# A change to a kernel

A Trainium2 kernel in Tile for eight cores. Each change is traced through the code before it is run; then its result is given, and at the end why.

## The inputs

From the reference program:

~~~python
kernel_name = 'mk_seq_postln_d1_jaxref_r4_0ec9a3'
~~~

The reference program's inputs, by name, type and shape, before any split over the cores:

~~~text
L0_attn_hidden_states: bfloat16 [4, 1024, 512]
L0_attn_Wq: bfloat16 [512, 512]
L0_attn_Wk: bfloat16 [512, 512]
L0_attn_Wv: bfloat16 [512, 512]
L0_attn_Wo: bfloat16 [512, 512]
L0_attn_learnable_bias: bfloat16 [32, 256]
L0_attn_softmax_offset: bfloat16 [32]
L0_ffn_weight: bfloat16 [512, 512]
L0_ffn_bias: bfloat16 [512]
~~~

## The kernel

This version passes the check below.

~~~python
import numpy as np
import ml_dtypes
import concourse.bass as bass
import concourse.tile as tile
from concourse import mybir
F32 = mybir.dt.float32
BF = mybir.dt.bfloat16
U32 = mybir.dt.uint32
ACT = mybir.ActivationFunctionType
ALU = mybir.AluOpType
AX = mybir.AxisListType
GROUPS = [list(range(8))]
S = 1024
D = 512
H = 16
HD = 16
NT = 4
S_BUFS, O_BUFS, M_BUFS = 3, 1, 1
def input_shard_spec():
    return {
        "L0_attn_hidden_states": (("core_a", "core_b"), None, None),
        "L0_attn_Wq": ("hbm", None),
        "L0_attn_Wk": ("hbm", None),
        "L0_attn_Wv": ("hbm", None),
        "L0_attn_learnable_bias": ("hbm", None),
        "L0_attn_softmax_offset": ("hbm",),
        "L0_ffn_weight": (("core_a", "core_b", "hbm"), None),
    }
def _tables():
    half = HD // 2
    inv = 1.0 / 10000.0 ** (np.arange(half, dtype=np.float32) / half)
    fr = np.outer(np.arange(S, dtype=np.float32), inv.astype(np.float32))
    c, s = np.cos(fr), np.sin(fr)
    p = np.arange(128) % HD
    cos = c[:, p % half].T
    sin = (np.where(p < half, -1.0, 1.0)[None, :] * s[:, p % half]).T
    cs = np.stack([cos, sin], axis=1)
    ident = np.eye(128)
    swap = np.zeros((128, 128))
    swap[np.arange(128), np.arange(128) ^ 8] = 1.0
    mats = np.stack([ident, swap, ident[::-1]], axis=1)
    mask = np.zeros((128, 8, 128))
    for h in range(8):
        mask[16 * h : 16 * h + 16, h, :] = 1.0
    f = lambda a: np.ascontiguousarray(a).astype(ml_dtypes.bfloat16)
    return f(cs), f(mats), f(mask)
def kernel(tc: tile.TileContext, ins: dict, outs: list) -> None:
    nc = tc.nc
    x = ins["L0_attn_hidden_states"]
    wq, wk, wv, wo = (ins["L0_attn_W" + c] for c in "qkvo")
    lb, off = ins["L0_attn_learnable_bias"], ins["L0_attn_softmax_offset"]
    wf, fb = ins["L0_ffn_weight"], ins["L0_ffn_bias"]
    out = outs[0]
    cs_np, mats_np, mask_np = _tables()
    cs_d = nc.inline_tensor(cs_np, name="rope_tab")
    mats_d = nc.inline_tensor(mats_np, name="mats_tab")
    mask_d = nc.inline_tensor(mask_np, name="mask_tab")
    pid = nc.partition_id()
    par = pid % 2
    bat = pid // 2
    from contextlib import ExitStack
    with ExitStack() as ctx:
        cst = ctx.enter_context(tc.sbuf_pool(name="cst", bufs=1))
        wk2 = ctx.enter_context(tc.sbuf_pool(name="wk2", bufs=2))
        ppool = ctx.enter_context(tc.sbuf_pool(name="ppool", bufs=8))
        ps_s = ctx.enter_context(tc.psum_pool(name="ps_s", bufs=S_BUFS))
        ps_o = ctx.enter_context(tc.psum_pool(name="ps_o", bufs=O_BUFS))
        ps_m = ctx.enter_context(tc.psum_pool(name="ps_m", bufs=M_BUFS))
        ROWL = 512
        epad = nc.dram_tensor("epad_d", [H, ROWL], BF)
        def ctile(shape, dt, name):
            return cst.tile(shape, dt, name=name)
        xr = x[0]
        lbt = ctile([H, 256], BF, "lbt")
        nc.scalar.dma_start(out=lbt[:], in_=lb[:, :])
        offb = ctile([128, H], BF, "offb")
        nc.scalar.dma_start(out=offb[:], in_=off[:].unsqueeze(0).to_broadcast([128, H]))
        wkT = ctile([128, 4, 256], BF, "wkT")
        wqT = ctile([128, 4, 256], BF, "wqT")
        wvT = ctile([128, 4, 256], BF, "wvT")
        woT = ctile([128, 4, 512], BF, "woT")
        xT = [ctile([128, 4, 256], BF, f"xT{t}") for t in range(NT)]
        cs = ctile([128, 2, S], BF, "cs")
        mats = ctile([128, 3, 128], BF, "mats")
        mask = ctile([128, 8, 128], BF, "mask")
        ident, swap, flip = mats[:, 0, :], mats[:, 1, :], mats[:, 2, :]
        nc.sync.dma_start_transpose(out=xT[0][:], in_=xr[0:256, :])
        nc.sync.dma_start_transpose(out=wkT[:], in_=wk[:, :])
        nc.scalar.dma_start(out=mats[:], in_=mats_d[:, :, :])
        nc.scalar.dma_start(out=cs[:, :, 0:256], in_=cs_d[:, :, 0:256])
        nc.sync.dma_start_transpose(out=wqT[:], in_=wq[:, :])
        nc.scalar.dma_start(out=mask[:], in_=mask_d[:, :, :])
        nc.sync.dma_start_transpose(out=wvT[:], in_=wv[:, :])
        warm = ctile([128, 512], BF, "warm")
        nc.gpsimd.memset(warm[:], 0.0)
        wps = ps_s.tile([128, 2, 512], F32, name="S")
        for i in range(9):
            nc.tensor.matmul(wps[:, i % 2, :], lhsT=warm[:, 0:128], rhs=warm[:], start=True, stop=True)
        ev = ctile([H, ROWL], BF, "ev")
        nc.vector.memset(ev[:, 0:128], 1.0)
        nc.vector.memset(ev[:, 384:ROWL], 0.0)
        nc.scalar.activation(ev[:, 128:384], lbt[:, ::-1], ACT.Exp)
        expoff = ctile([128, H], F32, "expoff")
        nc.scalar.activation(expoff[:], offb[:], ACT.Exp)
        nc.scalar.dma_start(out=epad[:, :], in_=ev[:])
        eb = ctile([128, H, 384], BF, "eb")
        for h0 in range(0, H, 8):
            base = epad[:, :]
            nc.scalar.dma_start(
                out=eb[:, h0 : h0 + 8, :],
                in_=bass.AP(tensor=base.tensor, offset=base.offset + h0 * ROWL,
                            ap=[[1, 128], [ROWL, 8], [1, 384]]),
            )
        nc.sync.dma_start_transpose(out=xT[1][:], in_=xr[256:512, :])
        nc.sync.dma_start(out=cs[:, :, 256:S], in_=cs_d[:, :, 256:S])
        for t in range(2, NT):
            nc.sync.dma_start_transpose(out=xT[t][:], in_=xr[256 * t : 256 * t + 256, :])
        nc.sync.dma_start_transpose(out=woT[:], in_=wo[:, :])
        wfr = ctile([64, 512], BF, "wfr")
        nc.sync.dma_start(out=wfr[:], in_=wf[:, :])
        fbias = ctile([128, 512], BF, "fbias")
        nc.sync.dma_start(out=fbias[:], in_=fb[:].unsqueeze(0).to_broadcast([128, 512]))
        xq = ctile([128, NT, 512], BF, "xq")
        for t in range(NT):
            src = xr[256 * t : 256 * t + 256, :]
            nc.sync.dma_start(out=xq[:, t, :], in_=src[bass.ds(par * 128, 128), :])
        mhalf = ctile([128, 1], F32, "mhalf")
        nc.vector.memset(mhalf[:], -0.5)
        def quant(src, outt, pool, P):
            am = pool.tile([P, 16], F32, name="q_am")
            nc.vector.tensor_reduce(
                out=am[:], in_=src.rearrange("p (g k) -> p g k", k=32), axis=AX.X,
                op=ALU.max, apply_absolute_value=True,
            )
            nc.vector.tensor_scalar_max(am[:], am[:], 1.1754943508222875e-38)
            sc = pool.tile([P, 16], F32, name="q_sc")
            nc.vector.tensor_scalar(
                out=sc[:].bitcast(U32), in0=am[:].bitcast(U32), scalar1=0x7F800000,
                scalar2=None, op0=ALU.bitwise_and,
            )
            s4 = pool.tile([P, 16], F32, name="q_s4")
            hi = pool.tile([P, 16], F32, name="q_hi")
            lo = pool.tile([P, 16], F32, name="q_lo")
            nc.vector.tensor_scalar_mul(s4[:], sc[:], 0.25)
            nc.vector.tensor_scalar_mul(hi[:], sc[:], 1.5)
            nc.vector.tensor_scalar_mul(lo[:], sc[:], -1.5)
            e = pool.tile([P, 512], F32, name="q_e")
            nc.vector.tensor_scalar(
                out=e[:].bitcast(U32), in0=src.bitcast(U32), scalar1=0x7F800000,
                scalar2=None, op0=ALU.bitwise_and,
            )
            g = lambda ap: ap.rearrange("p (g k) -> p g k", k=32)
            b = lambda ap: ap.unsqueeze(2).to_broadcast([P, 16, 32])
            nc.vector.tensor_tensor(out=g(e[:]), in0=g(e[:]), in1=b(s4[:]), op=ALU.max)
            r = pool.tile([P, 512], F32, name="q_r")
            C = 1.5 * 2.0**22
            nc.vector.scalar_tensor_tensor(out=r[:], in0=e[:], scalar=C, in1=src, op0=ALU.mult, op1=ALU.add)
            nc.vector.scalar_tensor_tensor(out=r[:], in0=e[:], scalar=-C, in1=r[:], op0=ALU.mult, op1=ALU.add)
            nc.vector.tensor_tensor(out=g(r[:]), in0=g(r[:]), in1=b(hi[:]), op=ALU.min)
            nc.vector.tensor_tensor(out=g(outt), in0=g(r[:]), in1=b(lo[:]), op=ALU.max)
        wfT = ctile([128, 8, 4, 64], BF, "wfT")
        def ffn_weight():
            wff = wk2.tile([64, 512], F32, name="x1")
            nc.gpsimd.tensor_copy(wff[:], wfr[:])
            wfq = wk2.tile([64, 512], BF, name="aq")
            quant(wff[:], wfq[:], wk2, 64)
            yield
            wfT_m = ctile([128, 4, 64], BF, "wfT_m")
            pt = ps_m.tile([128, 4, 64], BF, name="misc")
            for k in range(4):
                nc.tensor.transpose(pt[:, k, :], wfq[:, 128 * k : 128 * k + 128], ident[0:64, 0:64])
            nc.vector.tensor_copy(wfT_m[:], pt[:])
            with tc.collective(replica_groups=GROUPS, shared_outs=[wfT[:]], sems=1) as cc:
                (recv,) = cc.sems
                inc = cc.remote_dma_broadcast_einops(
                    wfT[:].rearrange("p s k n -> p s (k n)"),
                    wfT_m[:].rearrange("p k n -> p (k n)"), remote_sem=recv, repeat="R p f -> S p R f")
                cc.wait_inc(recv, inc, acquire=[wfT[:]])
            yield
        kT = [ctile([128, 2, 256], BF, f"kT{t}") for t in range(NT)]
        qm = [ctile([128, 2, 8, 128], BF, f"qm{n}") for n in range(8)]
        for n in range(2, 8):
            nc.gpsimd.memset(qm[n][:], 0.0)
        V = [ctile([128, 2, H, 17], BF, f"V{t}") for t in range(NT)]
        for t in range(NT):
            nc.gpsimd.memset(V[t][:, :, :, 16:17], 1.0)
        def proj(t):
            if t == 0:
                sa = ps_s.tile([128, 2, 512], F32, name="S")
                pss = iter([sa[:, 0, :], sa[:, 1, :]])
            def mps():
                if t == 0:
                    r = next(pss, None)
                    if r is not None:
                        return r
                return ps_m.tile([128, 512], F32, name="misc")[:]
            csv = [cs[:, i : i + 1, 256 * t : 256 * t + 256].to_broadcast([128, 2, 256]) for i in range(2)]
            def project(wT):
                ps = mps()
                for c in range(2):
                    for k in range(4):
                        nc.tensor.matmul(
                            ps[:, 256 * c : 256 * c + 256], lhsT=wT[:, k, 128 * c : 128 * c + 128],
                            rhs=xT[t][:, k, :], start=(k == 0), stop=(k == 3))
                    if c == 0:
                        yield None
                kb = wk2.tile([128, 2, 256], BF, name="kb")
                nc.scalar.copy(kb[:].rearrange("p c r -> p (c r)"), ps)
                if t == 0:
                    nc.tensor.matmul(ps, lhsT=swap, rhs=kb[:].rearrange("p c r -> p (c r)"), start=True, stop=True)
                    sw = ps.rearrange("p (c r) -> p c r", c=2)
                else:
                    sw_t = wk2.tile([128, 2, 256], BF, name="ksw")
                    for g in range(16):
                        q = g ^ 1
                        nc.sync.dma_start(out=sw_t[8 * g : 8 * g + 8], in_=kb[8 * q : 8 * q + 8])
                    sw = sw_t[:]
                yield kb, sw
            def rope(kb, sw, dst):
                m1 = wk2.tile([128, 2, 256], BF, name="m1")
                m2 = wk2.tile([128, 2, 256], BF, name="m2")
                eng = nc.vector if t == 0 else nc.gpsimd
                eng.tensor_tensor(out=m1[:], in0=kb[:], in1=csv[0], op=ALU.mult)
                nc.vector.tensor_tensor(out=m2[:], in0=sw, in1=csv[1], op=ALU.mult)
                nc.vector.tensor_tensor(out=dst, in0=m1[:], in1=m2[:], op=ALU.add)
            for kv in project(wqT):
                if kv is None:
                    yield
            qk_, qs_ = kv
            yield
            for kv in project(wkT):
                if kv is None:
                    yield
            kk_, ks_ = kv
            yield
            qr = wk2.tile([128, 2, 2, 128], BF, name="qr")
            rope(qk_, qs_, qr[:].rearrange("p c a r -> p c (a r)"))
            rope(kk_, ks_, kT[t][:])
            for a in range(2):
                n = 2 * t + a
                nc.vector.tensor_tensor(
                    out=qm[n][:], in0=qr[:, :, a, ::-1].unsqueeze(2).to_broadcast([128, 2, 8, 128]),
                    in1=mask[:].unsqueeze(1).to_broadcast([128, 2, 8, 128]), op=ALU.mult)
            yield
            ps = mps()
            for a in range(2):
                for k in range(4):
                    nc.tensor.matmul(
                        ps[:, 256 * a : 256 * a + 256], lhsT=xT[t][:, k, 128 * a : 128 * a + 128],
                        rhs=wvT[:, k, :], start=(k == 0), stop=(k == 3))
            nc.vector.tensor_copy(
                V[t][:, :, :, 0:16], ps.rearrange("p (a h d) -> p a h d", a=2, d=16))
            yield
        den_all = ctile([128, 8, H], F32, "den_all")
        mine_a = [ctile([128, 2, 2, 128], BF, f"mine_a{t}") for t in range(NT)]
        every_a = [ctile([128, 8, 512], BF, f"every_a{t}") for t in range(NT)]
        LAG = 3
        def tile_units(n):
            units = [(jb, ch) for jb in range(n, -1, -1) for ch in range(2)]
            if n == 7:
                pass
            return units
        def attention():
            pend = []
            Os = {}
            def finish(n):
                O = Os.pop(n)
                t, a = divmod(n, 2)
                dn = den_all[:, n, :]
                nc.vector.tensor_tensor(out=dn, in0=O[:, :, 16], in1=expoff[:], op=ALU.add)
                rc = wk2.tile([128, H], F32, name="rc")
                nc.vector.reciprocal(rc[:], dn)
                attn = wk2.tile([128, 256], BF, name="attn")
                nc.vector.tensor_tensor(
                    out=attn[:].rearrange("p (h d) -> p h d", d=16),
                    in0=O[:, :, 0:16], in1=rc[:].unsqueeze(2).to_broadcast([128, H, 16]), op=ALU.mult)
                pt = ps_m.tile([128, 2, 128], F32, name="misc")
                for k in range(2):
                    nc.tensor.matmul(pt[:, k, :], lhsT=attn[:, 128 * k : 128 * k + 128], rhs=flip,
                                     start=True, stop=True)
                nc.vector.tensor_copy(mine_a[t][:, a], pt[:])
                if a == 1:
                    exchange(t)
            def pv():
                n, jb, ch, P, first, last = pend.pop(0)
                if first and ch == 0:
                    Os[n] = ps_o.tile([128, H, 17], F32, name="O")
                O = Os[n]
                for h in range(8):
                    nc.tensor.matmul(
                        O[:, 8 * ch + h, :], lhsT=P[:, h, :], rhs=V[jb // 2][:, jb % 2, 8 * ch + h, :],
                        start=first and ch == 0 and h == 0, stop=last and ch == 1 and h == 7)
                if last and ch == 1:
                    finish(n)
            for n in range(8):
                us = tile_units(n)
                for i, (jb, ch) in enumerate(us):
                    st = ps_s.tile([128, 2, 512], F32, name="S")
                    for b in range(2):
                        nc.tensor.matmul(
                            st[:, b, :], lhsT=kT[jb // 2][:, ch, 128 * (jb % 2) : 128 * (jb % 2) + 128],
                            rhs=qm[n][:, ch, 4 * b : 4 * b + 4, :].rearrange("p h r -> p (h r)"),
                            start=True, stop=True)
                    P = ppool.tile([128, 8, 128], BF, name="P")
                    nc.scalar.activation(
                        P[:].rearrange("p h r -> p (h r)"), st[:].rearrange("p b c -> p (b c)"), ACT.Exp, scale=0.25)
                    dn = n - jb
                    if dn < 3:
                        nc.vector.tensor_tensor(
                            out=P[:], in0=P[:], in1=eb[:, 8 * ch : 8 * ch + 8, 128 * (2 - dn) : 128 * (2 - dn) + 128],
                            op=ALU.mult)
                    pend.append((n, jb, ch, P, i < 2, i >= len(us) - 2))
                    if len(pend) > LAG:
                        pv()
                    yield n
            while pend:
                pv()
            yield 8
        def exchange(t):
            with tc.collective(replica_groups=GROUPS, shared_outs=[every_a[t][:]], sems=1) as cc:
                (recv,) = cc.sems
                inc = cc.remote_dma_broadcast_einops(
                    every_a[t][:], mine_a[t][:].rearrange("p a c r -> p (a c r)"),
                    remote_sem=recv, repeat="R p f -> S p R f")
                cc.wait_inc(recv, inc, acquire=[every_a[t][:]])
        def layernorm(y, o):
            st = wk2.tile([128, 6], F32, name="bst")
            nc.vector.bn_stats(st[:], y[:])
            mv = wk2.tile([128, 2], F32, name="bmv")
            nc.vector.bn_aggr(mv[:], st[:])
            ve = wk2.tile([128, 1], F32, name="ve")
            nc.gpsimd.tensor_scalar_add(ve[:], mv[:, 1:2], 1e-5)
            rs = wk2.tile([128, 1], F32, name="rs")
            nc.gpsimd.tensor_tensor(out=rs[:], in0=ve[:], in1=mhalf[:], op=ALU.pow)
            nc.vector.tensor_scalar(out=o, in0=y[:], scalar1=mv[:, 0:1], scalar2=rs[:],
                                    op0=ALU.subtract, op1=ALU.mult)
        def post(t):
            attnT = wk2.tile([128, 4, 128], BF, name="attnT")
            nc.vector.tensor_copy(
                attnT[:].rearrange("p (s c) r -> p s (c r)", s=2),
                every_a[t][:].rearrange("p s (a f) -> p (s a) f", a=2)[:, bass.ds(4 * bat + par, 2, 2), :])
            ps = ps_m.tile([128, 512], F32, name="misc")
            for k in range(4):
                nc.tensor.matmul(ps[:], lhsT=attnT[:, k, :], rhs=woT[:, k, :], start=(k == 0), stop=(k == 3))
            y = wk2.tile([128, 512], F32, name="y")
            nc.vector.tensor_tensor(out=y[:], in0=ps[:], in1=xq[:, t, :], op=ALU.add)
            x1 = wk2.tile([128, 512], F32, name="x1")
            layernorm(y, x1[:])
            yield
            z = wk2.tile([128, 512], F32, name="z")
            nc.gpsimd.tensor_tensor(out=z[:], in0=x1[:], in1=fbias[:], op=ALU.add)
            a = wk2.tile([128, 512], BF, name="aq")
            quant(x1[:], a[:], wk2, 128)
            yield
            pt = ps_m.tile([128, 4, 128], BF, name="misc")
            for k in range(4):
                nc.tensor.transpose(pt[:, k, :], a[:, 128 * k : 128 * k + 128], ident)
            aT = wk2.tile([128, 4, 128], BF, name="aT")
            nc.vector.tensor_copy(aT[:], pt[:])
            ps = ps_m.tile([128, 512], F32, name="misc")
            for k in range(4):
                nc.tensor.matmul(ps[:], lhsT=aT[:, k, :], rhs=wfT[:, :, k, :], start=(k == 0), stop=(k == 3))
            y2 = wk2.tile([128, 512], F32, name="y2")
            nc.vector.tensor_tensor(out=y2[:], in0=ps[:], in1=z[:], op=ALU.add)
            yield
            mine = wk2.tile([128, 512], BF, name="mine")
            layernorm(y2, mine[:])
            every = wk2.tile([128, 8, 512], BF, name="every")
            with tc.collective(replica_groups=GROUPS, shared_outs=[every[:]], sems=1) as cc:
                (recv,) = cc.sems
                inc = cc.remote_dma_broadcast_einops(every[:], mine[:], remote_sem=recv, repeat="R p f -> S p R f")
                cc.wait_inc(recv, inc, acquire=[every[:]])
            for b in range(4):
                dst = out[b, 256 * t : 256 * t + 256, :].rearrange("(s p) c -> p s c", s=2)
                eng = nc.sync if b % 2 else nc.scalar
                eng.dma_start(out=dst, in_=every[:, 2 * b : 2 * b + 2, :])
        def drain(g):
            for _ in g:
                pass
        drain(proj(0))
        sides = {0: [proj(1)], 1: [proj(2), ffn_weight(), post(0)], 2: [proj(3), post(1)], 3: [post(2)]}
        nsteps = {0: 5, 1: 11, 2: 9, 3: 4}
        cur, done, cnt, queue = -1, 0, 0, []
        for n in attention():
            t = n // 2
            if t != cur:
                for g in queue:
                    drain(g)
                cur, done, cnt = t, 0, 0
                queue = list(sides.get(t, []))
                continue
            cnt += 1
            total = 8 * t + 6
            want = nsteps[t] * (cnt - LAG - 1) // (total - LAG - 1) if t == 3 else -(-cnt * nsteps[t] // total)
            while done < want and queue:
                if next(queue[0], "end") == "end":
                    queue.pop(0)
                    continue
                done += 1
        drain(post(3))
~~~

## The check

Each version is built for the chip and then run in the instruction-level simulator with its race detector on. The run must end, and the outputs must be finite and agree with the reference within bounds. A version can fail by a data race, a semaphore race, a deadlock, NaN or inf, wrong values, a read of memory that it has not written, or a refusal by the build. The simulator fills memory that was never written with NaN and refuses most reads of bytes that still belong to an earlier tile. Tile gives a tile its slot at its first write; tiles of one tag take their slots in the order in which the code first writes them, while other ready work may be reordered; a deadlock over slots is found when the kernel is built.

## Change 1, to the kernel above

~~~diff
--- before.py
+++ after.py
@@ -31,17 +31,14 @@
     inv = 1.0 / 10000.0 ** (np.arange(half, dtype=np.float32) / half)
     fr = np.outer(np.arange(S, dtype=np.float32), inv.astype(np.float32))
     c, s = np.cos(fr), np.sin(fr)
-    p = np.arange(128) % HD
+    p = np.arange(128)
     cos = c[:, p % half].T
-    sin = (np.where(p < half, -1.0, 1.0)[None, :] * s[:, p % half]).T
+    sin = (np.where(p < 64, 1.0, -1.0)[None, :] * s[:, p % half]).T
     cs = np.stack([cos, sin], axis=1)
     ident = np.eye(128)
-    swap = np.zeros((128, 128))
-    swap[np.arange(128), np.arange(128) ^ 8] = 1.0
-    mats = np.stack([ident, swap, ident[::-1]], axis=1)
+    mats = np.stack([ident, ident[::-1]], axis=1)
     mask = np.zeros((128, 8, 128))
-    for h in range(8):
-        mask[16 * h : 16 * h + 16, h, :] = 1.0
+    mask[p, p % 64 // 8, :] = 1.0
     f = lambda a: np.ascontiguousarray(a).astype(ml_dtypes.bfloat16)
     return f(cs), f(mats), f(mask)
 def kernel(tc: tile.TileContext, ins: dict, outs: list) -> None:
@@ -81,9 +78,9 @@
         woT = ctile([128, 4, 512], BF, "woT")
         xT = [ctile([128, 4, 256], BF, f"xT{t}") for t in range(NT)]
         cs = ctile([128, 2, S], BF, "cs")
-        mats = ctile([128, 3, 128], BF, "mats")
+        mats = ctile([128, 2, 128], BF, "mats")
         mask = ctile([128, 8, 128], BF, "mask")
-        ident, swap, flip = mats[:, 0, :], mats[:, 1, :], mats[:, 2, :]
+        ident, flip = mats[:, 0, :], mats[:, 1, :]
         nc.sync.dma_start_transpose(out=xT[0][:], in_=xr[0:256, :])
         nc.sync.dma_start_transpose(out=wkT[:], in_=wk[:, :])
         nc.scalar.dma_start(out=mats[:], in_=mats_d[:, :, :])
@@ -179,8 +176,6 @@
             yield
         kT = [ctile([128, 2, 256], BF, f"kT{t}") for t in range(NT)]
         qm = [ctile([128, 2, 8, 128], BF, f"qm{n}") for n in range(8)]
-        for n in range(2, 8):
-            nc.gpsimd.memset(qm[n][:], 0.0)
         V = [ctile([128, 2, H, 17], BF, f"V{t}") for t in range(NT)]
         for t in range(NT):
             nc.gpsimd.memset(V[t][:, :, :, 16:17], 1.0)
@@ -200,42 +195,35 @@
                 for c in range(2):
                     for k in range(4):
                         nc.tensor.matmul(
-                            ps[:, 256 * c : 256 * c + 256], lhsT=wT[:, k, 128 * c : 128 * c + 128],
+                            ps[:, 256 * c : 256 * c + 256], lhsT=wT[:, k, 128 * c : 128 * c + 128].rearrange("p (h s r) -> p s h r", s=2, r=8),
                             rhs=xT[t][:, k, :], start=(k == 0), stop=(k == 3))
                     if c == 0:
                         yield None
                 kb = wk2.tile([128, 2, 256], BF, name="kb")
                 nc.scalar.copy(kb[:].rearrange("p c r -> p (c r)"), ps)
-                if t == 0:
-                    nc.tensor.matmul(ps, lhsT=swap, rhs=kb[:].rearrange("p c r -> p (c r)"), start=True, stop=True)
-                    sw = ps.rearrange("p (c r) -> p c r", c=2)
-                else:
-                    sw_t = wk2.tile([128, 2, 256], BF, name="ksw")
-                    for g in range(16):
-                        q = g ^ 1
-                        nc.sync.dma_start(out=sw_t[8 * g : 8 * g + 8], in_=kb[8 * q : 8 * q + 8])
-                    sw = sw_t[:]
-                yield kb, sw
-            def rope(kb, sw, dst):
+                yield kb
+            def rope(kb, dst):
                 m1 = wk2.tile([128, 2, 256], BF, name="m1")
                 m2 = wk2.tile([128, 2, 256], BF, name="m2")
                 eng = nc.vector if t == 0 else nc.gpsimd
                 eng.tensor_tensor(out=m1[:], in0=kb[:], in1=csv[0], op=ALU.mult)
-                nc.vector.tensor_tensor(out=m2[:], in0=sw, in1=csv[1], op=ALU.mult)
+                for lo, hi in ((0, 64), (64, 0)):
+                    nc.vector.tensor_tensor(
+                        out=m2[lo : lo + 64], in0=kb[hi : hi + 64], in1=csv[1][hi : hi + 64], op=ALU.mult)
                 nc.vector.tensor_tensor(out=dst, in0=m1[:], in1=m2[:], op=ALU.add)
             for kv in project(wqT):
                 if kv is None:
                     yield
-            qk_, qs_ = kv
+            qk_ = kv
             yield
             for kv in project(wkT):
                 if kv is None:
                     yield
-            kk_, ks_ = kv
+            kk_ = kv
             yield
             qr = wk2.tile([128, 2, 2, 128], BF, name="qr")
-            rope(qk_, qs_, qr[:].rearrange("p c a r -> p c (a r)"))
-            rope(kk_, ks_, kT[t][:])
+            rope(qk_, qr[:].rearrange("p c a r -> p c (a r)"))
+            rope(kk_, kT[t][:])
             for a in range(2):
                 n = 2 * t + a
                 nc.vector.tensor_tensor(
@@ -372,8 +360,7 @@
                 cc.wait_inc(recv, inc, acquire=[every[:]])
             for b in range(4):
                 dst = out[b, 256 * t : 256 * t + 256, :].rearrange("(s p) c -> p s c", s=2)
-                eng = nc.sync if b % 2 else nc.scalar
-                eng.dma_start(out=dst, in_=every[:, 2 * b : 2 * b + 2, :])
+                nc.sync.dma_start(out=dst, in_=every[:, 2 * b : 2 * b + 2, :])
         def drain(g):
             for _ in g:
                 pass
~~~

### Trace

1. The diff, hunk by hunk.
   - `_tables`: `p` is no longer reduced mod 16, the sine sign is split at 64, `swap` goes, `mats` has two planes, and the mask uses index `p % 64 // 8`.
   - `mats` tile: [128, 2, 128], with `flip` at plane 1.
   - The Pool memsets of `qm[2..7]` are removed.
   - `project`: `lhsT` becomes a permuted view of `wT`. The swap matmul (t = 0) and the 16 DMAs into tag `ksw` (t > 0) go. It yields `kb` alone.
   - `rope`: `m2` is made by two 64-partition multiplies from `kb`.
   - `post`: all four output DMAs go on `nc.sync`.

2. Weight view. `wT[:, k, 128 * c : 128 * c + 128]` splits as (h s r) with s = 2, r = 8, so h = 8. The old column was 16h + 8s + r, and the new order is s, h, r, so output partition m = 64s + 8h + r. m = 0 takes column 0, m = 8 takes column 16 (head 1, low half), m = 63 takes 119, m = 64 takes 8, and m = 127 takes 127. The free steps are 8, 16 and 1 with counts 2, 8 and 8, giving 128 columns, which matches the 128 partitions of `ps`.

3. Is a three-free-dim stationary operand legal? It has partitions in dim 0 and element steps in the later dims. The Trainium skill's SBUF page describes operands as one start address plus step/count pairs of a 4-D layout, with later dims stepping along the partition. Every step stays inside the 1024-element row of `wT`. The base offset is 256k + 128c elements, which is bf16-aligned. Fast weight load cuts 128 columns into four chunks. The chunks here would start at element offsets 0, 64, 8 and 72, which are not evenly spaced. The skill does not say how code generation treats such a pattern, so some risk of a refusal remains; no printed line shows one.

4. Tables. `c[:, p % half]` gives frequency p % 8 = r on every row, as m = 64s + 8h + r requires. `sin` is +s for p < 64 and −s for p ≥ 64. `mask[p, p % 64 // 8, :] = 1.0` parses as (p % 64) // 8, so p = 0 → 0, p = 63 → 7, p = 64 → 0, p = 127 → 7. That is h in the new order, with 16 rows per head.

5. Does the rotation carry the right sign and rows? On the first trip lo = 0, hi = 64: `m2[0:64] = kb[64:128] * csv[1][64:128]`, which is −x2·sin, with x2 at 64 + 8h + r landing on 8h + r. On the second and last trip lo = 64, hi = 0: `m2[64:128] = kb[0:64] * csv[1][0:64]`, which is +x1·sin. Adding `m1 = kb * cos` gives x1·cos − x2·sin and x2·cos + x1·sin. The old table held −sin on the low rows and multiplied the swapped data, which is the same formula.

6. Operands of those multiplies. Both SBUF inputs start at partition `hi`, hence in one quadrant, so the pair is not the differing-quadrant case that the skill's Vector page warns can hang. The output starts at another quadrant (0 or 64), and that page models the output start separately from the inputs, only as a cause of an instruction being held. Shapes are [64, 2, 256] each. `csv[1]` is a broadcast view whose dim 0 is still the 128 partitions, so slicing it leaves the step-0 dim intact. The two writes cover all 128 rows of `m2` before the add reads it, and Tile tracks both on one queue.

7. Who still reads the old layout? `kT[t]` and `qm[n]` are both in the new order, and the score matmul contracts all 128 rows, so one common permutation leaves the sum unchanged. `qm` is masked by the new `mask`. `V` uses `wvT` with no permutation, and `O`, `attn` and `woT` stay in head-times-16 order. No value mismatch is left.

8. Do the removed memsets leave bytes unwritten? For n = 2t + a, `out=qm[n][:]` writes the whole [128, 2, 8, 128], and both inputs broadcast to it. Tile n is written in `proj(t)`, and attention reads `qm[n]` only after that generator is drained at the change of t. Closed.

9. `mats`. `np.stack([ident, ident[::-1]], axis=1)` is [128, 2, 128], equal to the tile. `ident` at plane 0 serves the transposes, including `ident[0:64, 0:64]`, and `flip` at plane 1 serves `finish`. No line still names `swap`, `qs_` or `ks_`.

10. Slots. Each `proj` writes two `kb` tiles into 2 slots, q then k, and both are read by `rope` before the next `proj` writes its first. `m1` and `m2` have two each. For t > 0, `ps` of tag `misc` (one bank) is now freed by the scalar copy as before. For t = 0 the halves `sa[:, 0]` and `sa[:, 1]` are each written once by their groups and read by the copy, with no second matmul over them. The groups c = 0 and c = 1 in one bank run one after the other, so the second group's `first_mm` clears bits that the first no longer needs. No circular wait appears.

11. Step counts. `project` still yields None once and the result once; only None is passed outward. `proj` therefore keeps its five outer yields (one per projection half, one after each projection, after rope, after V less the shared ones), and since no `yield` line in `proj` itself changed, `nsteps` keeps its meaning.

12. The count in step 11 is listed loosely: q None, after q, k None, after k, after rope, after V makes six yields. `nsteps[0] = 5` only paces the work; `for g in queue: drain(g)` finishes the rest at the tile change, as it did with the same yields.

13. Output DMAs on sync. Each reads a disjoint slice `every[:, 2 * b : 2 * b + 2, :]` after `cc.wait_inc(... acquire=[every[:]])`, and writes a different `out[b]`. Destinations do not overlap, so queue order is irrelevant to the data. The `every` slot is released after all four. The sync loads and transposes are written earlier and do not depend on these outputs, so waiting behind a collective cannot block what that collective needs.

14. Weighing. Values, coverage, slots and ordering all close. The riskiest new access is the permuted `lhsT` of step 3. The lines closing it on values are the `rearrange` itself with `mask[p, p % 64 // 8, :]` and the 64-split sine; a build refusal of that pattern is the residual doubt. The forecast is a pass.

Verdict before the run: it passes the check (chance of passing: 85 in 100).

### Result

The version was refused by the build.

~~~text
AssertionError: matmul: the stationary operand (lhsT) lowers to [[1024, 128], [8, 2], [16, 8], [1, 8]], which must be a [K, M] pattern with exactly one free dimension (got 4 dims including the partition dim); slice or rearrange lhsT so its free dims merge (the compiler back end: "RHS AP can only have one free dimension")
~~~

## Trying a fix

Step 3 left this access open; the build closes it. The stationary operand must have one free dimension. In `project`, the view `wT[:, k, 128 * c : 128 * c + 128].rearrange("p (h s r) -> p s h r", s=2, r=8)` lowers to [1024, 128] for the partitions, then [8, 2], [16, 8] and [1, 8]. The old slice was a single run of 128. Merging would need the s step to be 64 and the h step 8, but they are 8 and 16. The changed `lhsT` line is the fault. A repair can store the q and k weight columns in s, h, r order before the matmul. Copying once after the transposed loads does so and leaves the tables, mask and rope as changed. Other printed `lhsT` operands are plain slices.

~~~diff
--- before.py
+++ after.py
@@ -83,8 +83,10 @@
         ident, flip = mats[:, 0, :], mats[:, 1, :]
         nc.sync.dma_start_transpose(out=xT[0][:], in_=xr[0:256, :])
-        nc.sync.dma_start_transpose(out=wkT[:], in_=wk[:, :])
+        wk_raw = wk2.tile([128, 4, 256], BF, name="y")
+        nc.sync.dma_start_transpose(out=wk_raw[:], in_=wk[:, :])
         nc.scalar.dma_start(out=mats[:], in_=mats_d[:, :, :])
         nc.scalar.dma_start(out=cs[:, :, 0:256], in_=cs_d[:, :, 0:256])
-        nc.sync.dma_start_transpose(out=wqT[:], in_=wq[:, :])
+        wq_raw = wk2.tile([128, 4, 256], BF, name="y")
+        nc.sync.dma_start_transpose(out=wq_raw[:], in_=wq[:, :])
         nc.scalar.dma_start(out=mask[:], in_=mask_d[:, :, :])
         nc.sync.dma_start_transpose(out=wvT[:], in_=wv[:, :])
@@ -124,4 +126,9 @@
         mhalf = ctile([128, 1], F32, "mhalf")
         nc.vector.memset(mhalf[:], -0.5)
+        for raw, wT in ((wq_raw, wqT), (wk_raw, wkT)):
+            for s in range(2):
+                nc.vector.tensor_copy(
+                    wT[:].rearrange("p k (c s h r) -> p (k c) s h r", c=2, s=2, h=8)[:, :, s, :, :],
+                    raw[:].rearrange("p k (c h s r) -> p (k c) h s r", c=2, s=2, h=8)[:, :, :, s, :])
         def quant(src, outt, pool, P):
             am = pool.tile([P, 16], F32, name="q_am")
@@ -196,5 +203,5 @@
                     for k in range(4):
                         nc.tensor.matmul(
-                            ps[:, 256 * c : 256 * c + 256], lhsT=wT[:, k, 128 * c : 128 * c + 128].rearrange("p (h s r) -> p s h r", s=2, r=8),
+                            ps[:, 256 * c : 256 * c + 256], lhsT=wT[:, k, 128 * c : 128 * c + 128],
                             rhs=xT[t][:, k, :], start=(k == 0), stop=(k == 3))
                     if c == 0:
~~~

`lhsT` is again one run of 128 columns, now stored as 64s + 8h + r. Each copy has at most three free dimensions, and the two values of s fill every column of `wqT` and `wkT`. The raw tiles take 2048 bytes each, the size of tag `y`, so its two slots hold them until the copies finish and no space is added. The refusal may still hide a fault in the 64-partition multiplies; that is the main remaining doubt. Chance of passing: 85 in 100.

The patched version passed the check.

The run confirms that the build takes the plain `lhsT` slice and that the outputs agree; the patched version was not run on a chip. The patch cures the fault for the check, with the new head layout kept. It gives up loading `wqT` and `wkT` directly: four `nc.vector.tensor_copy` calls now stand between the transposed loads and the q and k projections. Reusing tag `y` was not tested apart from the copies.

## Why change 1 failed

The rule comes from the message: a matmul's stationary operand takes one free dimension. Neighbouring dims merge only where the outer step equals the inner step times the inner count; for r inside h that asks for 8. Before the change, the plain slice of 128 neighbouring columns met the rule, and the swap of halves was done on `kb` after the projection, so no weight view needed a new order.

On a chip. The build refuses this version, so no program exists and nothing reaches a chip.

The trace in hindsight. Step 3 asked the right question but weighed it from the general operand layout, "start address plus step/count pairs of a 4-D layout", as if a stationary operand might use all those dims. It saw uneven chunk starts, yet left only a small doubt with "no printed line shows one". Step 2 had already found steps 8, 16 and 1, which do not merge. The printed code gave a hint, not a proof: the other `lhsT` operands, such as `P[:, h, :]`, have one free dim, while `rhs=wfT[:, :, k, :]` has two on the moving side.

Step 14 then closed the line on values, which does not bear on legality. Step 11's "five outer yields" is six, as step 12 says.

Step 8's order and step 12's "only paces the work" are false too, though harmless here. `attention()` yields after it has traced a unit, so the first score matmuls of tile 2, which read `qm[2]` and `kT[1]`, are traced before the drain at the change of `t`. The five steps of `nsteps[0]`, all taken by `cnt` = 5, are what put `rope` and the `qm` writes of `proj(1)` ahead of them.

To carry over. When a change permutes a matmul's `lhsT` by a view, write out its step/count pairs and check that the free dims merge into one; a layout that other operands may use does not show that the stationary operand may.
